# A change to a kernel

A Trainium2 kernel in Tile for eight cores. Each change is traced through the code before it is run; then its result is given, and at the end why.

## The inputs

From the reference program:

~~~python
kernel_name = 'mk_prb_d1_jaxref_r8_a4035f'
~~~

The reference program's inputs, by name, type and shape, before any split over the cores:

~~~text
L0_attn_hidden_states: bfloat16 [16, 256, 128]
L0_attn_Wq: bfloat16 [128, 128]
L0_attn_bq: bfloat16 [128]
L0_attn_Wk: bfloat16 [128, 128]
L0_attn_bk: bfloat16 [128]
L0_attn_Wv: bfloat16 [128, 128]
L0_attn_bv: bfloat16 [128]
L0_ffn_norm1_w: bfloat16 [128]
L0_ffn_norm2_w: bfloat16 [128]
L0_ffn_Wq: bfloat16 [128, 128]
L0_ffn_Wdkv: bfloat16 [64, 128]
L0_ffn_Wuk: bfloat16 [128, 64]
L0_ffn_Wuv: bfloat16 [128, 64]
L0_ffn_Wo: bfloat16 [128, 128]
L0_ffn_ln_g: bfloat16 [64]
L0_ffn_ln_b: bfloat16 [64]
L0_ffn_gate_w: bfloat16 [4, 128]
L0_ffn_gate_b: bfloat16 [4]
L0_ffn_W1: bfloat16 [4, 512, 128]
L0_ffn_b1: bfloat16 [4, 512]
L0_ffn_W2: bfloat16 [4, 128, 512]
L0_ffn_b2: bfloat16 [4, 128]
~~~

## The kernel

This version passes the check below.

~~~python
import ml_dtypes
import numpy as np
from concourse import bass, mybir
from concourse.libnrt import (
    CoreAddress,
    get_dma_mask_from_physical,
    logical_to_physical_core_id,
)
F32 = mybir.dt.float32
BF16 = mybir.dt.bfloat16
ACT = mybir.ActivationFunctionType
ALU = mybir.AluOpType
AX = mybir.AxisListType
ENG = mybir.EngineType
SAFE = 70.0
def input_shard_spec():
    return {"L0_attn_hidden_states": (("core_a", "core_b", "hbm"), None, None)}
def _consts():
    p = np.arange(128)
    ident = np.eye(128)
    rot = np.zeros((128, 128))
    for h in range(16):
        for d in range(4):
            rot[8 * h + d + 4, 8 * h + d] = -1.0
            rot[8 * h + d, 8 * h + d + 4] = 1.0
    jm = np.zeros((128, 4))
    jm[p, (p // 8) % 4] = 1.0
    ho = np.zeros((128, 16))
    ho[p, p // 8] = 1.0
    a = np.concatenate([ident, rot, jm, ho, np.ones((128, 1))], axis=1)
    freq = 1.0 / 10000.0 ** ((p % 4) / 4.0)
    ang = freq[:, None] * np.arange(256)[None, :]
    avg = np.zeros((128, 128))
    avg[p, p // 2] = 0.25
    row0 = np.zeros((128, 128))
    row0[0] = 1.0
    b = np.concatenate([np.cos(ang), np.sin(ang), avg, row0], axis=1)
    key = np.arange(256)[None, None, :]
    qry = 2 * p[:, None, None] + np.arange(2)[None, :, None]
    c = np.where(key <= qry, 0.0, -1e30).reshape(128, 512)
    return [t.astype(ml_dtypes.bfloat16) for t in (a, b, c)]
def kernel(tc, ins, outs):
    nc = tc.nc
    I = {k.replace("L0_", ""): v for k, v in ins.items()}
    out = outs[0]
    x_in = I["attn_hidden_states"]
    ca_np, cb_np, cc_np = _consts()
    ca_d = nc.inline_tensor(ca_np)
    cb_d = nc.inline_tensor(cb_np)
    cc_d = nc.inline_tensor(cc_np)
    v, s, g_, t_ = nc.vector, nc.scalar, nc.gpsimd, nc.tensor
    with (
        tc.sbuf_pool(name="sb", bufs=1) as sb,
        tc.psum_pool(name="psS", bufs=2) as psS,
        tc.psum_pool(name="psO", bufs=1) as psO,
        tc.psum_pool(name="psA", bufs=3) as psA,
    ):
        def T(shape, dt, name):
            return sb.tile(shape, dt, name=name)
        def R(shape, dt, name, bufs=2):
            return sb.tile(shape, dt, name=name, tag=name, bufs=bufs)
        def PA(shape, dt=F32):
            return psA.tile(shape, dt, name="pa", tag="pa")
        def PO(shape=(128, 2, 16, 9)):
            return psO.tile(list(shape), F32, name="po", tag="po")
        def PSS(shape, dt=F32):
            return psS.tile(shape, dt, name="S", tag="S")
        x = T([128, 4, 128], BF16, "x")
        nc.sync.dma_start(
            out=x[:].rearrange("p (b a) d -> p b (a d)", a=2), in_=x_in.rearrange("b (p a) d -> p b (a d)", a=2)
        )
        ca = T([128, ca_np.shape[1]], BF16, "ca")
        s.dma_start(out=ca[:], in_=ca_d[:, :])
        ident, IR = ca[:, 0:128], ca[:, 0:256]
        jmask, hones, one1 = ca[:, 256:260], ca[:, 260:276], ca[:, 276:277]
        cols = T([128, 4], BF16, "cols")
        def column(eng, k, nm, n=128):
            eng.dma_start(out=cols[0:n, k : k + 1], in_=I[nm].rearrange("(p o) -> p o", o=1))
        column(nc.sync, 0, "ffn_norm1_w")
        wdkv = T([64, 128], BF16, "wdkv")
        nc.sync.dma_start(out=wdkv[:], in_=I["ffn_Wdkv"][:, :])
        wq_f = T([128, 128], BF16, "wq_f")
        s.dma_start(out=wq_f[:], in_=I["ffn_Wq"][:, :])
        mhalf = T([128, 4], F32, "mhalf")
        v.memset(mhalf[:], -0.5)
        warm = T([128, 1], F32, "warm")
        s.activation(warm[:], mhalf[:, 0:1], ACT.Exp)
        cb = T([128, cb_np.shape[1]], BF16, "cb")
        nc.sync.dma_start(out=cb[:], in_=cb_d[:, :])
        cs = cb[:, 0:512].rearrange("p (a t) -> p a t", a=2)
        avg, row0 = cb[:, 512:640], cb[:, 640:768]
        column(g_, 2, "ffn_ln_g", 64)
        column(g_, 3, "ffn_ln_b", 64)
        wukv = T([128, 2, 64], BF16, "wukv")
        nc.sync.dma_start(out=wukv[:, 0, :], in_=I["ffn_Wuk"][:, :])
        nc.sync.dma_start(out=wukv[:, 1, :], in_=I["ffn_Wuv"][:, :])
        gw = T([4, 128], BF16, "gw")
        nc.sync.dma_start(out=gw[:], in_=I["ffn_gate_w"][:, :])
        column(nc.sync, 1, "ffn_norm2_w")
        wo = T([128, 128], BF16, "wo")
        nc.sync.dma_start(out=wo[:], in_=I["ffn_Wo"][:, :])
        wqkv = T([128, 384], BF16, "wqkv")
        brow = T([128, 384], BF16, "brow")
        v.memset(brow[:], 0.0)
        for k, c in enumerate("qkv"):
            nc.sync.dma_start(out=wqkv[:, 128 * k : 128 * k + 128], in_=I["attn_W" + c][:, :])
        for k, c in enumerate("qkv"):
            nc.sync.dma_start(out=brow[0:1, 128 * k : 128 * k + 128], in_=I["attn_b" + c].rearrange("(o p) -> o p", o=1))
        w1T = T([128, 4, 512], BF16, "w1T")
        nc.sync.dma_start_transpose(out=w1T[:].rearrange("p e h -> p (e h)").unsqueeze(1), in_=I["ffn_W1"].rearrange("e h d -> (e h) d"))
        w2T = T([128, 4, 512], BF16, "w2T")
        nc.sync.dma_start_transpose(out=w2T[:], in_=I["ffn_W2"].rearrange("e d h -> (e d) h"))
        gb = T([128, 4], BF16, "gb")
        nc.sync.dma_start(out=gb[:], in_=I["ffn_gate_b"].rearrange("(o p) -> o p", o=1).to_broadcast([128, 4]))
        b1 = T([128, 512], BF16, "b1")
        v.memset(b1[:], 0.0)
        nc.sync.dma_start(out=b1[0:4, :], in_=I["ffn_b1"][:, :])
        b2 = T([128, 128], BF16, "b2")
        v.memset(b2[:], 0.0)
        nc.sync.dma_start(out=b2[0:4, :], in_=I["ffn_b2"][:, :])
        cm = T([128, 2, 256], BF16, "cm")
        nc.sync.dma_start(out=cm[:].rearrange("p a c -> p (a c)"), in_=cc_d[:, :])
        tie = T([128, 2, 4], F32, "tie")
        for e in range(4):
            v.memset(tie[:, :, e], 4.0 - e)
        vx = T([128, 4, 16, 9], BF16, "vx")
        g_.memset(vx[:], 1.0)
        oh16 = T([128, 2, 2, 128], BF16, "oh16")
        v.memset(oh16[:], 0.0)
        ones = T([128, 128], BF16, "ones")
        v.memset(ones[:], 1.0)
        P1z = [T([128, 2, 4, 256], BF16, f"P1z{n}") for n in range(4)]
        for n in range(4):
            if n < 2:
                v.memset(P1z[n][:, :, :, 0:128], 0.0)
        bad = T([128, 1], BF16, "bad")
        v.memset(bad[:], 0.0)
        colf = T([128, 4], F32, "colf")
        xn16 = T([128, 4, 128], BF16, "xn16")
        h116 = T([128, 4, 128], BF16, "h116")
        nmr = T([128, 4], F32, "nmr")
        hT = T([128, 512], BF16, "hT")
        xT = T([128, 512], BF16, "xT")
        xrT = T([128, 512], BF16, "xrT")
        mv = T([128, 4, 2], F32, "mv")
        ve = T([128, 2, 4], F32, "ve")
        rr = T([128, 2, 4], F32, "rr")
        rstd, rh = rr[:, 0, :], rr[:, 1, :]
        def ln_stats(b):
            s2 = slice(2 * b, 2 * b + 2)
            sts = []
            for i in (2 * b, 2 * b + 1):
                sts.append(R([128, 6], F32, "st", 4))
                v.bn_stats(sts[-1][:], x[:, i, :])
            for k, i in enumerate((2 * b, 2 * b + 1)):
                v.bn_aggr(mv[:, i, :], sts[k][:])
            v.tensor_scalar(ve[:, 1, s2], mv[:, s2, 1], 1.0 + 1e-6, 1e-11, ALU.mult, ALU.add)
            g_.tensor_tensor(rh[:, s2], ve[:, 1, s2], mhalf[:, 0:2], ALU.pow)
        def ln_rstd():
            v.tensor_scalar(ve[:, 0, :], mv[:, :, 1], 1e-5, None, ALU.add)
            g_.tensor_tensor(rstd, ve[:, 0, :], mhalf[:], ALU.pow)
        def ln_h(b):
            pt = PA([128, 256], BF16)
            for k, i in enumerate((2 * b, 2 * b + 1)):
                v.tensor_scalar(h116[:, i, :], x[:, i, :], mv[:, i, 0:1], rh[:, i : i + 1], ALU.subtract, ALU.mult)
                t_.transpose(pt[:, 128 * k : 128 * k + 128], h116[:, i, :], ident)
            dst = hT[:, 256 * b : 256 * b + 256].rearrange("p (c a) -> p a c", a=2)
            src = pt[:].rearrange("p (a c) -> p a c", a=2)
            s.copy(dst, src)
        wqT = T([128, 256], BF16, "wqT")
        wdT = T([128, 64], BF16, "wdT")
        wkvT = T([64, 384], BF16, "wkvT")
        def mla_weights_q():
            p = PA([128, 64])
            t_.matmul(p[:], wdkv[:], ident[0:64, 0:64], start=True, stop=True)
            s.activation(wdT[:], p[:], ACT.Copy, scale=colf[:, 0:1])
            p = PA([128, 256])
            t_.matmul(p[:], wq_f[:], IR, start=True, stop=True)
            s.activation(wqT[:], p[:], ACT.Copy, scale=colf[:, 0:1])
        def mla_weights_kv():
            p = PA([64, 384])
            t_.matmul(p[:, 0:256], wukv[:, 0, :], IR, start=True, stop=True)
            t_.matmul(p[:, 256:384], wukv[:, 1, :], ident, start=True, stop=True)
            s.copy(wkvT[:], p[:])
        qT = T([128, 4, 512], BF16, "qT")
        qra = T([128, 512], BF16, "qra")
        kT = T([128, 512], BF16, "kT")
        latT = T([64, 512], BF16, "latT")
        lat = T([128, 4, 64], BF16, "lat")
        mvl = T([128, 4, 2], F32, "mvl")
        rl = T([128, 4], F32, "rl")
        jmf = T([128, 4], F32, "jmf")
        pzs, pqs, pts, pvs, pks, pxs = {}, {}, {}, {}, {}, {}
        def mla_z(b):
            s2 = slice(2 * b, 2 * b + 2)
            pz = pzs[b] = PO([128, 2, 64]) if b == 0 else PA([128, 2, 64])
            for k in range(2):
                i = 2 * b + k
                t_.matmul(pz[:, k, :], hT[:, 128 * i : 128 * i + 128], wdT[:], start=True, stop=True)
        def mla_zstats(b):
            s2 = slice(2 * b, 2 * b + 2)
            pz = pzs[b]
            sts = [R([128, 6], F32, "st", 4) for k in range(2)]
            for k in range(2):
                v.bn_stats(sts[k][:], pz[:, k, :])
            for k in range(2):
                v.bn_aggr(mvl[:, 2 * b + k, :], sts[k][:])
            tm2 = R([128, 2], F32, "tm2")
            v.tensor_scalar(tm2[:], mvl[:, s2, 1], 1e-5, None, ALU.add)
            g_.tensor_tensor(rl[:, s2], tm2[:], mhalf[:, 0:2], ALU.pow)
        def mla_q(b):
            sl = slice(256 * b, 256 * b + 256)
            pq = PSS([128, 2, 256])
            for k in range(2):
                t_.matmul(pq[:, k, :], wqT[:, 128 * k : 128 * k + 128], hT[:, sl], start=True, stop=True)
            pqs[b] = pq
        def mla_qrope(b):
            sl = slice(256 * b, 256 * b + 256)
            qc = R([128, 2, 256], BF16, "qc")
            v.tensor_tensor(qc[:], pqs[b][:], cs, ALU.mult)
            v.tensor_tensor(qra[:, sl], qc[:, 0, :], qc[:, 1, :], ALU.add)
        def mla_qmask(b):
            sl = slice(256 * b, 256 * b + 256)
            for j in range(4):
                v.tensor_scalar(qT[:, j, sl], qra[:, sl], jmask[:, j : j + 1], None, ALU.mult)
        def mla_lat(b):
            sl = slice(256 * b, 256 * b + 256)
            pt = PA([64, 2, 128], BF16)
            for k in range(2):
                i = 2 * b + k
                v.tensor_scalar(lat[:, i, :], pzs[b][:, k, :], mvl[:, i, 0:1], rl[:, i : i + 1], ALU.subtract, ALU.mult)
                t_.transpose(pt[:, k, :], lat[:, i, :], ident)
            pts[b] = pt
        def mla_latT(b):
            sl = slice(256 * b, 256 * b + 256)
            pt = pts[b]
            s.activation(latT[:, sl], pt[:].rearrange("p a c -> p (a c)"), ACT.Identity, bias=colf[0:64, 3:4], scale=colf[0:64, 2:3])
        def mla_kv(b):
            s2 = slice(2 * b, 2 * b + 2)
            sl = slice(256 * b, 256 * b + 256)
            pk = PA([128, 2, 256])
            for k in range(2):
                t_.matmul(pk[:, k, :], wkvT[:, 128 * k : 128 * k + 128], latT[:, sl], start=True, stop=True)
            pv = PA([128, 2, 128])
            for k in range(2):
                i = 2 * b + k
                t_.matmul(pv[:, k, :], latT[:, 128 * i : 128 * i + 128], wkvT[:, 256:384], start=True, stop=True)
            pks[b], pvs[b] = pk, pv
        def mla_krope(b):
            sl = slice(256 * b, 256 * b + 256)
            kc = R([128, 2, 256], BF16, "qc")
            v.tensor_tensor(kc[:], pks[b][:], cs, ALU.mult)
            v.tensor_tensor(kT[:, sl], kc[:, 0, :], kc[:, 1, :], ALU.add)
        def mla_v(b):
            s2 = slice(2 * b, 2 * b + 2)
            pv = pvs[b]
            s.copy(
                vx[:, s2, :, 0:8].rearrange("p a h d -> p (a h) d"),
                pv[:].rearrange("p a (h d) -> p (a h) d", d=8),
            )
        sqk = T([128, 2, 512], BF16, "sqk")
        mqk = T([16, 2], F32, "mqk")
        flag = T([1, 1], mybir.dt.int32, "flag")
        def bound_square(n):
            src = (qra, kT)[n]
            g_.tensor_tensor(sqk[:, n, :], src[:], src[:], ALU.mult)
        def bound_sum():
            pb = pts["bound"] = PSS([16, 2, 512])
            for n in range(2):
                t_.matmul(pb[:, n, :], hones, sqk[:, n, :], start=True, stop=True)
        def bound_max():
            for n in range(2):
                v.tensor_reduce(mqk[:, n : n + 1], pts["bound"][:, n, :], AX.X, ALU.max)
        def bound_flag():
            ok = T([16, 1], F32, "ok")
            v.tensor_tensor(ok[:], mqk[:, 0:1], mqk[:, 1:2], ALU.mult)
            v.tensor_scalar(ok[:], ok[:], 8.0 * SAFE ** 2, None, ALU.is_lt)
            v.tensor_scalar(bad[0:16, :], ok[:], -1.0, 1.0, ALU.mult, ALU.add)
            p = pts["flag"] = PA([1, 1])
            t_.matmul(p[:], bad[:], one1, start=True, stop=True)
        attn = T([128, 4, 128], BF16, "attn")
        scale = float(8.0 ** -0.5)
        def normalise(b, po):
            rs = R([128, 2, 16], F32, "rs")
            v.reciprocal(rs[:], po[:, :, :, 8])
            v.tensor_tensor(
                attn[:, 2 * b : 2 * b + 2, :].rearrange("p a (h d) -> p (a h) d", d=8),
                po[:, :, :, 0:8].rearrange("p a h d -> p (a h) d"),
                rs[:].rearrange("p a h -> p (a h)").unsqueeze(2).to_broadcast([128, 32, 8]),
                ALU.mult,
            )
        def att_scores(b, n):
            c0 = 256 * b
            gp, r = n % 2, n // 2
            S = PSS([128, 2, 512])
            for gi in range(2):
                g = 2 * gp + gi
                rows = slice(32 * g, 32 * g + 32)
                if r == 0:
                    lhs, rhs = kT[rows, c0 + 128 : c0 + 256], qT[rows, :, c0 + 128 : c0 + 256]
                else:
                    lhs, rhs = kT[rows, c0 : c0 + 128], qT[rows, 2 * r - 2 : 2 * r, c0 : c0 + 256]
                t_.matmul(S[:, gi, :], lhs, rhs, start=True, stop=True, tile_position=(32 * g, 0))
            return S
        masks = []
        def att_exp(b, n, S):
            gp, r = n % 2, n // 2
            if r == 0:
                P = P1z[2 * b + gp][:].rearrange("p g j q -> p (g j) q")[:, :, 128:256]
                s.activation(P, S[:].rearrange("p g (j q) -> p (g j) q", j=4), ACT.Exp, scale=scale)
                masks.append(g_.affine_select(P, P, pattern=[[0, 8], [1, 128]], compare_op=ALU.is_ge, fill=0.0, base=0, channel_multiplier=-1))
                return None
            P = R([128, 4, 256], BF16, "P0", 4)
            s.activation(P[:].rearrange("p j q -> p (j q)"), S[:].rearrange("p g c -> p (g c)"), ACT.Exp, scale=scale)
            g_.affine_select(
                P[:, :, 0:128], P[:, :, 0:128], pattern=[[0, 4], [1, 128]],
                compare_op=ALU.is_ge, fill=0.0, base=0, channel_multiplier=-1,
            )
            return P
        def att_pv(b, n, P, po):
            gp, r = n % 2, n // 2
            for gi in range(2):
                for jj in range(2):
                    j = 2 * r - 2 + jj
                    h = 4 * (2 * gp + gi) + j
                    for k in range(2):
                        t_.matmul(po[:, k, h, :], P1z[2 * b + gp][:, gi, j, k::2], vx[:, 2 * b + 1, h, :], start=True, stop=False)
                        t_.matmul(po[:, k, h, :], P[:, 2 * gi + jj, k::2], vx[:, 2 * b, h, :], start=False, stop=True)
        def attention_max(b):
            po = PO()
            for k in range(2):
                for g in range(4):
                    rows = slice(32 * g, 32 * g + 32)
                    sc = R([128, 4, 256], F32, "sc", 1)
                    for hh in range(2):
                        S = PSS([128, 2, 256])
                        for jj in range(2):
                            t_.matmul(
                                S[:, jj, :], qT[rows, 2 * hh + jj, 256 * b + k : 256 * b + 256 : 2], kT[rows, 256 * b : 256 * b + 256],
                                start=True, stop=True, tile_position=(32 * g, 0),
                            )
                        v.scalar_tensor_tensor(
                            sc[:, 2 * hh : 2 * hh + 2], S[:], scale, cm[:, k, :].unsqueeze(1).to_broadcast([128, 2, 256]), ALU.mult, ALU.add
                        )
                    mx = R([128, 4], F32, "mx", 1)
                    v.tensor_reduce(mx[:], sc[:], AX.X, ALU.max)
                    v.tensor_tensor(sc[:], sc[:], mx[:].unsqueeze(2).to_broadcast([128, 4, 256]), ALU.subtract)
                    pe = R([128, 4, 256], BF16, "pe", 1)
                    s.activation(pe[:], sc[:], ACT.Exp)
                    pp = PA([128, 4, 2, 128], BF16)
                    for j in range(4):
                        for c in range(2):
                            t_.transpose(pp[:, j, c, :], pe[:, j, 128 * c : 128 * c + 128], ident)
                    peT = R([128, 4, 2, 128], BF16, "peT", 1)
                    v.tensor_copy(peT[:], pp[:])
                    for j in range(4):
                        h = 4 * g + j
                        for c in range(2):
                            t_.matmul(po[:, k, h, :], peT[:, j, c, :], vx[:, 2 * b + c, h, :], start=(c == 0), stop=(c == 1))
            normalise(b, po)
        eq = T([128, 4, 128], BF16, "eq")
        kn = T([128, 4, 128], BF16, "kn")
        kv = T([128, 4, 128], BF16, "kv")
        qeT = T([128, 512], BF16, "qeT")
        nmx = T([128, 4, 2], F32, "nmx")
        sm = T([128, 4, 2], F32, "sm")
        rsm = T([128, 4, 2], F32, "rsm")
        base = T([128, 4, 128], F32, "base")
        pls = {}
        def lm_x(b):
            pt = PA([128, 2, 128], BF16)
            for k in range(2):
                i = 2 * b + k
                s.activation(xn16[:, i, :], x[:, i, :], ACT.Identity, bias=nmr[:, i : i + 1], scale=rstd[:, i : i + 1])
                t_.transpose(pt[:, k, :], xn16[:, i, :], ident)
            pxs[b] = pt
        def lm_xT(b):
            pt = pxs[b]
            s.copy(xT[:, 256 * b : 256 * b + 256], pt[:].rearrange("p a c -> p (a c)"))
        def lm_proj(i):
            pl = pls[i] = PA([128, 384])
            t_.matmul(pl[:], xT[:, 128 * i : 128 * i + 128], wqkv[:], start=True, stop=False)
            t_.matmul(pl[:], row0, brow[:], start=False, stop=True)
        def lm_max(i):
            pl = pls[i]
            v.tensor_reduce(nmx[:, i, :], pl[:, 0:256].rearrange("p (a c) -> p a c", a=2), AX.X, ALU.max, negate=True)
        def lm_exp(i):
            pl = pls[i]
            s.activation(eq[:, i, :], pl[:, 0:128], ACT.Exp, bias=nmx[:, i, 0:1], accum_out=sm[:, i, 0:1])
            s.activation(kn[:, i, :], pl[:, 128:256], ACT.Exp, bias=nmx[:, i, 1:2], accum_out=sm[:, i, 1:2])
        def lm_kn(i):
            pl = pls[i]
            v.reciprocal(rsm[:, i, :], sm[:, i, :])
            v.tensor_scalar(kn[:, i, :], kn[:, i, :], rsm[:, i, 1:2], None, ALU.mult)
            v.tensor_tensor(kv[:, i, :], kn[:, i, :], pl[:, 256:384], ALU.mult)
        def landmark_b(b):
            pt = PA([128, 2, 128], BF16)
            for k in range(2):
                t_.transpose(pt[:, k, :], eq[:, 2 * b + k, :], ident)
            v.tensor_copy(qeT[:, 256 * b : 256 * b + 256], pt[:].rearrange("p a c -> p (a c)"))
            pm = PA([128, 128])
            for k in range(2):
                t_.matmul(pm[:], avg, kn[:, 2 * b + k, :], start=(k == 0), stop=(k == 1))
            klm = R([128, 128], BF16, "klm")
            v.tensor_copy(klm[:], pm[:])
            yield
            pmg = PA([128, 2, 128])
            for k in range(2):
                t_.matmul(pmg[:, 1, :], kn[:, 2 * b + k, :], kv[:, 2 * b + k, :], start=(k == 0), stop=(k == 1))
            t_.matmul(pmg[:, 0, :], klm[:], klm[:], start=True, stop=True)
            mg = R([128, 2, 128], BF16, "mg")
            s.copy(mg[:], pmg[:])
            yield
            pg = PA([128, 128])
            t_.matmul(pg[:], mg[:, 0, :], mg[:, 1, :], start=True, stop=True)
            MG = R([128, 128], BF16, "MG")
            s.copy(MG[:], pg[:])
            yield
            pl2 = PA([128, 2, 128])
            for k in range(2):
                i = 2 * b + k
                t_.matmul(pl2[:, k, :], qeT[:, 128 * i : 128 * i + 128], MG[:], start=True, stop=True)
            for k in range(2):
                i = 2 * b + k
                v.scalar_tensor_tensor(base[:, i, :], pl2[:, k, :], rsm[:, i, 0:1], x[:, i, :], ALU.mult, ALU.add)
            yield
        woX = T([128, 136], BF16, "woX")
        gwf = T([128, 4], F32, "gwf")
        gw16 = T([128, 8], BF16, "gw16")
        wgf = T([128, 4], F32, "wgf")
        sgw = T([128, 4], F32, "sgw")
        lgx = T([128, 4, 4], F32, "lgx")
        def hi_lo(dst, src):
            v.tensor_copy(dst[:, 0:4], src)
            v.tensor_tensor(dst[:, 4:8], src, dst[:, 0:4], ALU.subtract)
        def x_transpose():
            p = PSS([128, 4, 128], BF16)
            for i in range(4):
                t_.transpose(p[:, i, :], x[:, i, :], ident)
            s.copy(xrT[:], p[:].rearrange("p a c -> p (a c)"))
        def w1_scale(e):
            v.tensor_scalar(w1T[:, e, :], w1T[:, e, :], colf[:, 1:2], None, ALU.mult)
        def wo_transpose():
            p = PA([128, 128], BF16)
            t_.transpose(p[:], wo[:], ident)
            pts["wo"] = p
        def gate_weights():
            v.tensor_copy(colf[:, 1:2], cols[:, 1:2])
            p = PA([128, 4])
            t_.matmul(p[:], gw[:], ident[0:4, 0:4], start=True, stop=True)
            yield
            v.tensor_scalar(gwf[:], p[:], colf[:, 1:2], None, ALU.mult)
            hi_lo(gw16, gwf[:])
            yield
            p = PA([128, 2, 2, 4])
            t_.matmul(p[:, 0].rearrange("p a c -> p (a c)"), wo[:], gw16[:], start=True, stop=True)
            t_.matmul(p[:, 1].rearrange("p a c -> p (a c)"), ones[:], gw16[:], start=True, stop=True)
            pc = R([128, 2, 2, 4], F32, "pc")
            v.tensor_copy(pc[:], p[:])
            v.tensor_tensor(wgf[:], pc[:, 0, 0, :], pc[:, 0, 1, :], ALU.add)
            v.tensor_tensor(sgw[:], pc[:, 1, 0, :], pc[:, 1, 1, :], ALU.add)
            hi_lo(woX[:, 128:136], wgf[:])
            yield
            p = PA([128, 4, 2, 4])
            for i in range(4):
                t_.matmul(p[:, i].rearrange("p a c -> p (a c)"), xrT[:, 128 * i : 128 * i + 128], gw16[:], start=True, stop=True)
            lt = R([128, 4, 2, 4], F32, "lt")
            v.tensor_copy(lt[:], p[:])
            v.tensor_tensor(lgx[:], lt[:, :, 0, :], lt[:, :, 1, :], ALU.add)
            v.tensor_tensor(
                lt[:, :, 0, :], mv[:, :, 0].unsqueeze(2).to_broadcast([128, 4, 4]),
                sgw[:].unsqueeze(1).to_broadcast([128, 4, 4]), ALU.mult,
            )
            v.tensor_tensor(lgx[:], lgx[:], lt[:, :, 0, :], ALU.subtract)
            v.tensor_tensor(lgx[:], lgx[:], rstd.unsqueeze(2).to_broadcast([128, 4, 4]), ALU.mult)
            yield
        bs2 = T([128, 4, 128], F32, "bs2")
        osb = T([128, 4, 128], BF16, "osb")
        attnT = T([128, 512], BF16, "attnT")
        def tail(b):
            s2 = slice(2 * b, 2 * b + 2)
            pt = PA([128, 2, 128], BF16)
            for k in range(2):
                t_.transpose(pt[:, k, :], attn[:, 2 * b + k, :], ident)
            v.tensor_copy(attnT[:, 256 * b : 256 * b + 256], pt[:].rearrange("p a c -> p (a c)"))
            pw = PA([128, 2, 136]) if b == 0 else PO((128, 2, 136))
            t_.matmul(pw[:, :, 0:128], ident, xn16[:, s2, :], start=True, stop=False)
            yield
            for k in range(2):
                i = 2 * b + k
                t_.matmul(pw[:, k, 0:128], attnT[:, 128 * i : 128 * i + 128], woX[:, 0:128], start=False, stop=False)
                t_.matmul(pw[:, k, 128:136], attnT[:, 128 * i : 128 * i + 128], woX[:, 128:136], start=False, stop=(k == 1))
            yield
            ss = R([128, 2], F32, "ss")
            for k in range(2):
                sq = R([128, 128], F32, "sq", 4)
                s.activation(sq[:], pw[:, k, 0:128], ACT.Square, scale=float(128.0 ** -0.5), accum_out=ss[:, k : k + 1])
            yield
            r2 = R([128, 2], F32, "r2")
            v.tensor_scalar(ss[:], ss[:], 1e-6, None, ALU.add)
            g_.tensor_tensor(r2[:], ss[:], mhalf[:, 0:2], ALU.pow)
            lg = R([128, 2, 4], F32, "lg")
            v.tensor_tensor(lg[:], pw[:, :, 128:132], lgx[:, s2, :], ALU.add)
            v.tensor_tensor(lg[:], pw[:, :, 132:136], lg[:], ALU.add)
            yield
            lm = R([128, 2], F32, "lm")
            for k in range(2):
                v.scalar_tensor_tensor(lg[:, k, :], lg[:, k, :], r2[:, k : k + 1], gb[:], ALU.mult, ALU.add)
            x2r = R([128, 2, 128], BF16, "x2r")
            for k in range(2):
                s.activation(x2r[:, k, :], pw[:, k, 0:128], ACT.Copy, scale=r2[:, k : k + 1])
            v.tensor_reduce(lm[:], lg[:], AX.X, ALU.max)
            for k in range(2):
                v.scalar_tensor_tensor(lg[:, k, :], lg[:, k, :], lm[:, k : k + 1], tie[:, k, :], ALU.is_ge, ALU.mult)
            lt = R([128, 2], F32, "lt2")
            v.tensor_reduce(lt[:], lg[:], AX.X, ALU.max)
            oh = R([128, 2, 4], F32, "oh")
            v.tensor_tensor(oh[:], lg[:], lt[:].unsqueeze(2).to_broadcast([128, 2, 4]), ALU.is_equal)
            v.tensor_tensor(oh16[:, b, :, 0:4], lg[:], lt[:].unsqueeze(2).to_broadcast([128, 2, 4]), ALU.is_equal)
            yield
            po = PA([128, 2, 128], BF16)
            for k in range(2):
                t_.transpose(po[:, k, :], oh16[:, b, k, :], ident)
            ohT = R([128, 256], BF16, "ohT")
            s.copy(ohT[:], po[:].rearrange("p a c -> p (a c)"))
            yield
            xmT = R([128, 4, 2, 128], BF16, "xmT")
            xms = [R([128, 4, 128], BF16, "xm", 4) for k in range(2)]
            for k in range(2):
                for e in range(4):
                    if k == 0 or e < 2:
                        v.tensor_scalar(xms[k][:, e, :], x2r[:, k, :], oh[:, k, e : e + 1], None, ALU.mult)
                    else:
                        s.activation(xms[k][:, e, :], x2r[:, k, :], ACT.Copy, scale=oh[:, k, e : e + 1])
            for k in range(2):
                pxm = PA([128, 4, 128], BF16)
                for e in range(4):
                    t_.transpose(pxm[:, e, :], xms[k][:, e, :], ident)
                (v.tensor_copy if k == 0 else s.copy)(xmT[:, :, k, :], pxm[:])
            yield
            def add_b2():
                for k in range(2):
                    t_.matmul(pw[:, k, 0:128], ohT[:, 128 * k : 128 * k + 128], b2[:], start=False, stop=True, skip_group_check=True)
                v.tensor_tensor(bs2[:, s2, :], base[:, s2, :], pw[:, :, 0:128], ALU.add)
            if b == 0:
                add_b2()
                yield
            hsb = R([128, 4, 256], BF16, "hsb")
            for j in range(4):
                H = PSS([128, 256])
                for e in range(4):
                    t_.matmul(H[:], w1T[:, e, 128 * j : 128 * j + 128], xmT[:, e].rearrange("p k c -> p (k c)"), start=(e == 0), stop=False)
                t_.matmul(H[:], b1[:, 128 * j : 128 * j + 128], ohT[:], start=False, stop=True)
                s.activation(hsb[:, j, :], H[:], ACT.Relu)
                yield
                if b == 1 and j == 2:
                    add_b2()
                    yield
            pys = []
            for k in range(2):
                i = 2 * b + k
                py = PA([128, 4, 128])
                for j in range(4):
                    t_.matmul(py[:], hsb[:, j, 128 * k : 128 * k + 128], w2T[:, j], start=(j == 0), stop=(j == 3))
                pys.append(py)
                yield
            for k, e in ((0, 0), (0, 1), (0, 2), (1, 0), (0, 3), (1, 1), (1, 2), (1, 3)):
                i = 2 * b + k
                dst = bs2[:, i, :] if e < 3 else osb[:, i, :]
                v.scalar_tensor_tensor(dst, pys[k][:, e, :], oh[:, k, e : e + 1], bs2[:, i, :], ALU.mult, ALU.add)
            yield
        recv = T([128, 8, 4, 128], BF16, "recv")
        ov = out.rearrange("(r b) (p a) d -> r p b (a d)", b=2, a=2)
        def step(gen, n=1):
            for _ in range(n):
                next(gen, None)
        def run(gen):
            for _ in gen:
                pass
        with tc.manual_schedule(engines={ENG.PE, ENG.Activation, ENG.DVE, ENG.Pool}):
            gw_, lb0, lb1 = gate_weights(), landmark_b(0), landmark_b(1)
            t0, t1 = tail(0), tail(1)
            ln_stats(0)
            ln_stats(1)
            v.tensor_copy(colf[:, 0:1], cols[:, 0:1])
            ln_rstd()
            x_transpose()
            mla_weights_q()
            ln_h(0)
            ln_h(1)
            mla_z(0)
            mla_q(0)
            mla_z(1)
            mla_weights_kv()
            mla_zstats(0)
            v.scalar_tensor_tensor(nmr[:], mv[:, :, 0], -1.0, rstd, ALU.mult, ALU.mult)
            mla_zstats(1)
            for n in (2, 3):
                g_.memset(P1z[n][:, :, :, 0:128], 0.0)
            v.tensor_copy(colf[0:64, 2:4], cols[0:64, 2:4])
            mla_lat(0)
            lm_x(0)
            mla_latT(0)
            lm_xT(0)
            mla_kv(0)
            mla_qrope(0)
            mla_q(1)
            lm_x(1)
            mla_v(0)
            mla_qmask(0)
            wo_transpose()
            lm_xT(1)
            s.copy(woX[:, 0:128], pts["wo"][:])
            mla_krope(0)
            S = {0: att_scores(0, 0)}
            mla_qrope(1)
            S[1] = att_scores(0, 1)
            step(gw_)
            lm_proj(0)
            mla_lat(1)
            step(gw_)
            lm_max(0)
            P = {0: att_exp(0, 0, S[0])}
            def before(n):
                if n == 0:
                    mla_qmask(1)
                    step(gw_)
                elif n == 1:
                    bound_square(0)
                    mla_latT(1)
                    lm_exp(0)
                elif n == 2:
                    lm_exp(1)
                elif n == 3:
                    bound_square(1)
                elif n == 4:
                    lm_exp(2)
                elif n == 5:
                    lm_exp(3)
                elif n == 9:
                    step(t0)
                elif n == 10:
                    step(t0, 2)
            def after(n):
                if n == 0:
                    lm_proj(1)
                    lm_max(1)
                elif n == 1:
                    mla_kv(1)
                    lm_kn(0)
                elif n == 2:
                    mla_krope(1)
                    lm_proj(2)
                    lm_kn(1)
                elif n == 3:
                    lm_max(2)
                    mla_v(1)
                    lm_proj(3)
                    w1_scale(0)
                    w1_scale(1)
                elif n == 4:
                    lm_max(3)
                    w1_scale(2)
                    w1_scale(3)
                    lm_kn(2)
                    step(gw_)
                elif n == 5:
                    lm_kn(3)
                elif n == 8:
                    step(t0)
                    step(lb0)
            po = {}
            for n in range(12):
                if n:
                    P[n] = att_exp(n // 6, n % 6, S[n])
                before(n)
                if n + 2 < 12:
                    S[n + 2] = att_scores((n + 2) // 6, (n + 2) % 6)
                m = n - 1
                if m % 6 == 2:
                    po[m // 6] = PO()
                if m >= 0 and m % 6 >= 2:
                    att_pv(m // 6, m % 6, P[m], po[m // 6])
                if m % 6 == 5 and m > 0:
                    normalise(m // 6, po[m // 6])
                after(n)
            step(t0)
            step(lb0)
            att_pv(1, 5, P[11], po[1])
            step(lb0)
            step(t0, 2)
            normalise(1, po[1])
            step(lb0)
            step(t0)
            bound_sum()
            step(t1)
            step(t0)
            bound_max()
            step(t1)
            step(lb1)
            step(t1, 2)
            step(t0)
            step(t0)
            bound_flag()
            step(t1)
            v.tensor_copy(flag[:], pts["flag"][:])
            step(t0)
            step(lb1)
            step(t0)
            step(t1)
            step(t1)
            step(t0)
            step(t1)
            step(lb1)
            step(t1)
            step(lb1)
            run(t0)
            run(t1)
            unsafe = nc.values_load(
                flag[0:1, 0:1], engines=[ENG.PE, ENG.Activation, ENG.DVE, ENG.Pool], min_val=0, max_val=16
            )
        with tc.If(unsafe != 0, preferred_fallthrough_block=False):
            for b in range(2):
                attention_max(b)
                run(tail(b))
        tc.hold_ready_signals([list(range(8))], behind=masks[1].ins)
        with tc.collective(replica_groups=[list(range(8))], shared_outs=[recv[:]], sems=1) as cc:
            for arm in tc.SwitchCoreId([ENG.Pool, ENG.SP, ENG.Activation], n=128):
                rank = arm.logical % 8
                chip0 = arm.logical - rank
                if rank:
                    dst = logical_to_physical_core_id(chip0, arm.node_id_4)
                    ca_ = CoreAddress.from_physical(dst)
                    cc.remote_dma(
                        recv[:, rank, :, :], osb[:], remote_sem=cc.sems[0],
                        pid=ca_.pnc, routing_id=ca_.rid,
                        dma_engine_mask=get_dma_mask_from_physical(arm.pa.phys, dst),
                    )
                else:
                    cc.wait_entry_barrier(synchronizes=[recv[:]])
                    total = 0
                    for r in range(1, 8):
                        src = logical_to_physical_core_id(chip0 + r, arm.node_id_4)
                        total += bin(get_dma_mask_from_physical(src, arm.pa.phys)).count("1")
                    nc.sync.dma_start(out=ov[0], in_=osb[:].rearrange("p (b a) d -> p b (a d)", a=2))
                    cc.wait_inc(cc.sems[0], total, acquire=[recv[:]])
                    rv = recv[:].rearrange("p r (b a) d -> p r b (a d)", a=2)
                    for eng, lo, hi in ((nc.sync, 1, 4), (nc.scalar, 4, 8)):
                        for b in range(2):
                            eng.dma_start(out=ov[lo:hi, :, b].rearrange("r p f -> p r f"), in_=rv[:, lo:hi, b])
~~~

## The check

Each version is built for the chip and then run in the instruction-level simulator with its race detector on. The run must end, and the outputs must be finite and agree with the reference within bounds. A version can fail by a data race, a semaphore race, a deadlock, NaN or inf, wrong values, a read of memory that it has not written, or a refusal by the build. The simulator fills memory that was never written with NaN and refuses most reads of bytes that still belong to an earlier tile. Tile gives a tile its slot at its first write; tiles of one tag take their slots in the order in which the code first writes them, while other ready work may be reordered; a deadlock over slots is found when the kernel is built.

## Change 1, to the kernel above

~~~diff
--- before.py
+++ after.py
@@ -378,9 +378,11 @@
             pt = pxs[b]
             s.copy(xT[:, 256 * b : 256 * b + 256], pt[:].rearrange("p a c -> p (a c)"))
         def lm_proj(i):
-            pl = pls[i] = PA([128, 384])
-            t_.matmul(pl[:], xT[:, 128 * i : 128 * i + 128], wqkv[:], start=True, stop=False)
-            t_.matmul(pl[:], row0, brow[:], start=False, stop=True)
+            if i == 2:
+                pls["late"] = PSS([128, 2, 512])
+            pl = pls[i] = PA([128, 384]) if i < 2 else pls["late"][:, i - 2, 0:384]
+            t_.matmul(pl[:, 0:384], xT[:, 128 * i : 128 * i + 128], wqkv[:], start=True, stop=False)
+            t_.matmul(pl[:, 0:384], row0, brow[:], start=False, stop=True)
         def lm_max(i):
             pl = pls[i]
             v.tensor_reduce(nmx[:, i, :], pl[:, 0:256].rearrange("p (a c) -> p a c", a=2), AX.X, ALU.max, negate=True)
@@ -633,10 +635,6 @@
                     lm_exp(1)
                 elif n == 3:
                     bound_square(1)
-                elif n == 4:
-                    lm_exp(2)
-                elif n == 5:
-                    lm_exp(3)
                 elif n == 9:
                     step(t0)
                 elif n == 10:
@@ -650,25 +648,24 @@
                     lm_kn(0)
                 elif n == 2:
                     mla_krope(1)
-                    lm_proj(2)
                     lm_kn(1)
                 elif n == 3:
-                    lm_max(2)
                     mla_v(1)
-                    lm_proj(3)
                     w1_scale(0)
                     w1_scale(1)
                 elif n == 4:
-                    lm_max(3)
                     w1_scale(2)
                     w1_scale(3)
-                    lm_kn(2)
                     step(gw_)
-                elif n == 5:
-                    lm_kn(3)
+                elif n == 6:
+                    step(lb0)
                 elif n == 8:
                     step(t0)
-                    step(lb0)
+                elif n == 11:
+                    lm_proj(2)
+                    lm_proj(3)
+                    lm_max(2)
+                    lm_max(3)
             po = {}
             for n in range(12):
                 if n:
@@ -685,11 +682,15 @@
                     normalise(m // 6, po[m // 6])
                 after(n)
             step(t0)
+            lm_exp(2)
+            lm_exp(3)
+            att_pv(1, 5, P[11], po[1])
+            step(t0, 2)
+            lm_kn(2)
             step(lb0)
-            att_pv(1, 5, P[11], po[1])
+            normalise(1, po[1])
+            lm_kn(3)
             step(lb0)
-            step(t0, 2)
-            normalise(1, po[1])
             step(lb0)
             step(t0)
             bound_sum()
@@ -712,9 +713,9 @@
             step(t0)
             step(t1)
             step(lb1)
+            run(t0)
             step(t1)
             step(lb1)
-            run(t0)
             run(t1)
             unsafe = nc.values_load(
                 flag[0:1, 0:1], engines=[ENG.PE, ENG.Activation, ENG.DVE, ENG.Pool], min_val=0, max_val=16
~~~

### Trace

1. Hunks, in order.
   - `lm_proj`: for i = 2, 3 the target moves from tag "pa" (psA) to one `PSS([128, 2, 512])` tile named `pls["late"]`, tag "S", one plane per i; both matmuls now slice `pl[:, 0:384]`.
   - `before`: `lm_exp(2)` and `lm_exp(3)` are removed at n = 4, 5.
   - `after`: `lm_proj`, `lm_max` and `lm_kn` for 2 and 3 leave n = 2..5. `step(lb0)` moves from n = 8 to n = 6. Both projections and maxima go to n = 11.
   - After the loop: `lm_exp(2)`, `lm_exp(3)`, `lm_kn(2)` and `lm_kn(3)` are placed among `att_pv(1, 5, ...)`, `step(t0, 2)`, `normalise(1, ...)` and three `step(lb0)`.
   - End: `run(t0)` goes ahead of one `step(t1)` and one `step(lb1)`.

2. Shape and banks of the new tile. [128, 2, 512] fp32 is 4096 B per partition, two banks, the same as the S tile of `att_scores`, so tag "S" does not grow. psS holds 2 x 2 banks, psO one (2·16·9·4 = 1152 B), psA three (largest tile 2048 B): 8 of 8, unchanged. Plane 0 is bytes 0..1535 of the first bank and plane 1 is bytes 2048..3583, in the second. Each matmul output is 384 fp32 = 1536 B, inside one bank.

3. Accumulation. `start=True` for i = 3 clears has_written bits. The Trainium skill's PSUM page says the zero region is the whole 2 KiB bank holding the output, and only that bank. Plane 1's start therefore cannot disturb plane 0, and each plane has one group that is finished by `row0, brow` before the next begins. The groups are sound.

4. Indexing. `pls["late"][:, i - 2, 0:384]` is an access pattern of [128, 384]. `pl[:, 0:384]`, `pl[:, 0:256].rearrange(...)` and `pl[:, 256:384]` slice it again, as the code already does with `ident[0:64, 0:64]` on `ident = ca[:, 0:128]`. For i < 2, `pl` is still the tile and `pl[:, 0:384]` is its whole width. For i = 3, `i == 2` is false, so the tile from i = 2 is reused; i = 2 is called first at n = 11.

5. Slots of tag "S". Does the late tile block behind something that is blocked by it? S[10] is written at n = 8 and S[11] at n = 9. `att_exp` reads S[10] at n = 10 and S[11] at n = 11, at the top of the trip. The late tile, first written in `after(11)`, needs S[10]'s slot, whose only reader is an Exp issued a trip earlier. The next S writer is `bound_sum`, which can take S[11]'s slot. Then `step(t0)` (its 9th step) writes H while the bound tile is still unread by `bound_max`, so it needs the late slot. The last late reader is `lm_kn(3)`, placed before `bound_sum`, and its inputs come from earlier Act and DVE work. No cycle.

6. Slots of tag "pa" up to n = 6. After `mla_lat(1)`, pl0 and the latent transpose are live; pl1 joins at n = 0. At n = 1 `mla_latT(1)` frees the transpose and `mla_kv(1)` writes pk. pv is a fourth tile and waits for `lm_kn(0)`, whose inputs (`lm_exp(0)`, pl0) do not depend on PE work behind pv. `mla_krope(1)` and `lm_kn(1)` at n = 2 and `mla_v(1)` at n = 3 free the rest. The gate tile at n = 4 is written and read in its own step. At n = 6 `step(lb0)` needs two tiles, and up to three are free.

7. Slots of "pa" later. `tail(0)`'s first step at n = 8 takes pt and the long-lived pw. After the loop `step(t0, 2)` takes the one-hot transpose, copied by `s.copy`, then two pxm tiles, copied by DVE and Act. `pmg` in the following `step(lb0)` waits for one of those copies. Both precede it in code and depend only on PE work already queued. pg and pl2 likewise find a slot beside pw. The chain is open-ended forward.

8. Does `lb0` at n = 6 read unwritten data? Its first step transposes `eq[:, 0..1]` and multiplies `kn[:, 0..1]`. `lm_exp(0)` and `lm_exp(1)` run at n = 1, 2; `lm_kn(0)` and `lm_kn(1)` in `after(1)` and `after(2)`. Everything is written four trips earlier.

9. Does batch 1 of the landmark path read anything early? xT's columns 256..511 come from `lm_xT(1)` before the loop. nmx for 2 and 3 comes at n = 11, then `lm_exp` fills eq, kn and sm, then `lm_kn` makes rsm, scales kn and makes kv. The first reader is `step(lb1)`, after `bound_max()`; `lm_kn(3)` stands well before it.

10. Generator counts. lb0 still takes four steps before `add_b2` of t0: n = 6 plus three after the loop; the fourth writes `base[:, 0..1]`. t0 takes one step at n = 8, one at n = 9, two at n = 10, then one, two, and the next is its 8th, the `add_b2` step. t1 has eight steps before `run(t0)`. Then come j = 1, the fourth `step(lb1)`, which writes `base[:, 2..3]`, and `run(t1)`, whose `add_b2` comes after j = 2. Both bases are written first.

11. `run(t0)` earlier. t0 has had 14 steps, so both py tiles exist and only the accumulation into `bs2` and `osb` remains. It reads oh of batch 0, whose tag has two buffers, one per tail. Moving it frees two "pa" slots before lb1's pl2.

12. Engine order and bank conflicts. `lm_exp(3)` on Act may run beside `lm_kn(2)` on DVE, but these touch different banks of the late tile. `lm_max(2)` beside PE's plane 1 write is also in another bank. The same-bank pair `lm_max(3)` then `lm_exp(3)` is ordered by the nmx dependence. Act reaches `lm_exp(2)` after t0's fifth step, which needs DVE results queued earlier or alongside, none behind `lm_exp`.

13. Fallback and collective. The `If` body reads vx, kT, base, lgx and xn16, all complete by then. `masks[1]` is still the n = 1 mask. osb has the same writers.

14. Weighing. No step leaves a fault standing. The riskiest new access is the late tile held in one of two S slots until `lm_kn(3)`; it is closed by that call standing ahead of `bound_sum()` and of t0's first H. The forecast is a pass, with a small remainder for a slot cycle in the builder's own ordering.

Verdict before the run: it passes the check (chance of passing: 89 in 100).

### Result

The version passed the check.

## Why change 1 passed

A near version deadlocked:

~~~text
concourse.bass_interp.DeadlockException: Deadlock detected!
Tile pa_671 (needed by I-672, InstMatmult from kernel.py::523) is waiting for a slot of tag 'pa' (without tag= or offset=, a tile's tag is its name) of pool 'psA' (bufs=3); all of that tag's slots are held by pa_551, pa_580, pa_613.
If the tiles on a line above must be live at the same time, raise bufs= for their tag or give some of them another tag.
Core 0, ins I-673, InstMatmult from kernel.py::523 deadlocked waiting for instruction I-672, InstMatmult from kernel.py::523 to start in instruction I-673
[cut]
~~~

From that version to this one:

~~~diff
--- before.py
+++ after.py
@@ -379,7 +379,9 @@
             s.copy(xT[:, 256 * b : 256 * b + 256], pt[:].rearrange("p a c -> p (a c)"))
         def lm_proj(i):
-            pl = pls[i] = PA([128, 384])
-            t_.matmul(pl[:], xT[:, 128 * i : 128 * i + 128], wqkv[:], start=True, stop=False)
-            t_.matmul(pl[:], row0, brow[:], start=False, stop=True)
+            if i == 2:
+                pls["late"] = PSS([128, 2, 512])
+            pl = pls[i] = PA([128, 384]) if i < 2 else pls["late"][:, i - 2, 0:384]
+            t_.matmul(pl[:, 0:384], xT[:, 128 * i : 128 * i + 128], wqkv[:], start=True, stop=False)
+            t_.matmul(pl[:, 0:384], row0, brow[:], start=False, stop=True)
         def lm_max(i):
             pl = pls[i]
@@ -660,7 +662,6 @@
                 elif n == 8:
                     step(t0)
-                elif n == 9:
+                elif n == 11:
                     lm_proj(2)
-                elif n == 10:
                     lm_proj(3)
                     lm_max(2)
~~~

The tight resource is the three-slot tag "pa" while `tail(0)` is open. `pw` holds one slot from `tail(0)`'s first step until `add_b2`, its eighth. After the loop `step(t0, 2)` needs one "pa" tile for the one-hot transposes and two for `pxm`. That fits only because `lm_proj(2)` and `lm_proj(3)` now write `pls["late"] = PSS([128, 2, 512])`: with `pw` held, two slots serve these short-lived tiles.

In the near version both projections used `PA`. All slots were then held (pa_551, pa_580, pa_613, likely `pw` and the two projections), and pa_671 is likely the one-hot tile, I-672 and I-673 being its two transposes. The projection slots are freed by `lm_kn(2)` and `lm_kn(3)`. On DVE these stand behind the seventh step's `v.tensor_copy`, which reads `pxm`, whose transposes stand behind I-672 on PE. That closes the cycle.

The rule comes from the message and the code: in fixed engine order, a new tile's slot must not depend on work queued behind its own writer.

Tag "S" also holds: the late tile takes the slot of `S[10]`, already read, and `lm_kn(3)` stands before `bound_sum()` and t0's first `H`.

On a chip. No chip run of this version is shown, and a pass in the simulator leaves that open.

The trace in hindsight. The forecast was right. Step 7 decided it: beside `pw`, the one-hot tile and the two `pxm` tiles share the remaining "pa" slots, and each release depends only on earlier queued work. Step 5 closes the matching risk on tag "S". Step 14 ranks the late S tile as riskiest, whereas the near run locates the pressure on "pa", where the move removed it. The counts hold on recount: t0's `add_b2` is its 8th step, t0 has taken 14 and t1 eight before `run(t0)`. The pass settles the closing doubt about a slot cycle in the builder.

To carry over. When a tile that outlives several steps shares a small tag with an open generator's long-lived tile, count the tag's slots at each later first write and check that the release which that write needs is not queued behind it, on its own engine's chain or through another engine's; then recheck the tag the tile moved to.
